# A change to a kernel

A Trainium2 kernel in raw Bass. Each change is traced through the code before it is run; then its result is given, and at the end why.

## The inputs

The reference program's inputs, by name, type and shape:

~~~text
x: float32 [8, 128, 256]
ctx_2048: float32 [8, 128, 256]
mask_BxS2_bk0: bool [8, 128]
L0_attn_W_attn: float32 [256, 768]
L0_attn_W_proj: float32 [256, 256]
L0_attn_lambda_q1: float32 [256]
L0_attn_lambda_k1: float32 [256]
L0_attn_lambda_q2: float32 [256]
L0_attn_lambda_k2: float32 [256]
L0_xattn_W_fc: float32 [256, 256]
L0_xattn_b_fc: float32 [256]
L0_xattn_W_q: float32 [256, 256]
L0_xattn_b_q: float32 [256]
L0_xattn_W_k: float32 [256, 256]
L0_xattn_b_k: float32 [256]
L0_xattn_W_v: float32 [256, 256, 1, 1]
L0_xattn_b_v: float32 [256]
L0_ffn_ln1_w: float32 [256]
L0_ffn_ln2_w: float32 [256]
L0_ffn_kv_d_w: float32 [256, 64]
L0_ffn_q_d_w: float32 [256, 64]
L0_ffn_k_u_w: float32 [64, 128]
L0_ffn_v_u_w: float32 [64, 256]
L0_ffn_q_u_w: float32 [64, 128]
L0_ffn_rope_k_w: float32 [256, 128]
L0_ffn_rope_q_w: float32 [64, 128]
L0_ffn_o_w: float32 [256, 256]
L0_ffn_sh_gate: float32 [256, 128]
L0_ffn_sh_up: float32 [256, 128]
L0_ffn_sh_down: float32 [128, 256]
L0_ffn_r_gate: float32 [7, 256, 128]
L0_ffn_r_up: float32 [7, 256, 128]
L0_ffn_r_down: float32 [7, 128, 256]
L0_ffn_router_w: float32 [256, 7]
L0_ffn_router_b: float32 [7]
L1_attn_Wq: float32 [256, 256]
L1_attn_Wk: float32 [256, 256]
L1_attn_Wv: float32 [256, 256]
L1_attn_Wo: float32 [256, 256]
L1_attn_gamma: float32 [16]
L1_attn_beta: float32 [16]
L1_ffn_router_w: float32 [64, 256]
L1_ffn_gate_up_proj: float32 [64, 128, 256]
L1_ffn_down_proj: float32 [64, 256, 64]
L1_ffn_shared_gate_w: float32 [64, 256]
L1_ffn_shared_up_w: float32 [64, 256]
L1_ffn_shared_down_w: float32 [256, 64]
L1_ffn_shared_expert_gate_w: float32 [1, 256]
~~~

## The kernel

This version passes the check below. Parts that the changes do not touch are left out, as marked.

~~~python
from contextlib import ExitStack
import numpy as np
import concourse.bass as bass
from concourse import mybir
F32 = mybir.dt.float32
BF16 = mybir.dt.bfloat16
U8 = mybir.dt.uint8
ALU = mybir.AluOpType
ACT = mybir.ActivationFunctionType
AX_X = mybir.AxisListType.X
P = 128
NB = 8
D = 256
KC = D // P
NH = 16
HD = D // NH
EPS = 1e-5
# ... lines 18 to 34 left out
class Phase:
    total = {}
    def __init__(self, name, fires, turns=NB):
        self.name, self.fires = name, fires
        self.base = dict(Phase.total)
        for s, n in fires.items():
            Phase.total[s] = Phase.total.get(s, 0) + n * turns
def build(nc, t_in, out):
    Phase.total = {}
    common = {"xcur": 1, "xt_ps": 1, "xt_sb": 1}
    attn = dict(common, qk_ps=1, v_ps=1, va_sb=1, mv_sb=1, s_ps=2, o_ps=1, rec=1, o_sb=1,
                z_sb=1)
    norm = dict(bst=1, bag=1, bve=1, bpw=1, x_out=1)
    soft = dict(attn, mx=2, sub=2, exp=2, pt_ps=4, pt_a=2, pt_d=2)
    proj = dict(ot_ps=1, ot_sb=1, pr_ps=1)
    ATTN0 = Phase("attn0", dict(soft, **norm, qk_a=1, **proj))
    XATTN0 = Phase("xattn0", dict(soft, **norm, qk_a=1, rf_ps=1, rf_sb=1, rn_ps=1, xbv=1, x_ref=1))
    MLA0 = Phase("mla0", dict(soft, rms_v=1, rms_e=1, rms_p=1, xc0=1, lat_ps=1, lat_sb=1, rope_a=1, rope_b=1, raw_p=1,
# ... lines 53 to 66 stand in the diff
            return ctx.enter_context(nc.sbuf_tensor(name, shape, dt))
        def sem(name):
            return ctx.enter_context(nc.semaphore(name))
        X = sb("X", [P, NB, D])
        H = sb("H", [P, NB, D])
        CTX = sb("CTX", [P, NB, D])
        CTXT = sb("CTXT", [P, KC, NB, P])
        HT = sb("HT", [P, KC, NB, P])
        VA = sb("VA", [P, NB, NH, HD + 1])
        W = {n: sb(n, [P, c]) for n, c in WEIGHTS.items()}
        R = {n: sb("row_" + n, [P, c]) for n, c in ROWS.items()}
# ... lines 78 to 81 left out
        VALID = sb("VALID", [P, NB])
# ... lines 83 to 85 left out
        neghalf = sb("neghalf", [P, 32])
# ... lines 87 to 91 left out
        xT = sb("xT", [P, KC, P])
# ... lines 93 to 99 left out
        SM = sb("SM", [P, NH, P])
        PR = sb("PR", [P, NH, P])
        PT = sb("PT", [P, NH, P])
        mx = sb("mx", [P, NH])
        rec = sb("rec", [P, NH])
        O = sb("O", [P, D])
        OT = sb("OT", [P, KC, P])
        z = sb("z", [P, D])
        bst = sb("bst", [P, 6])
# ... lines 109 to 114 stand in the diff
        fms = sb("fms", [P, 4, 2 * NH])
        lg = sb("lg", [P, E1])
# ... lines 117 to 131 left out
        S = ctx.enter_context(nc.psum_tensor("S", [P, 2048], F32))
# ... lines 133 to 139 left out
        sems = {n: sem("s_" + n) for n in names}
# ... lines 141 to 146 left out
        s_gu, s_sil, s_h0, s_hid, s_dn = sem("s_gu"), sem("s_sil"), sem("s_h0"), sem("s_hid"), sem("s_dn")
        WGROUP = {"w0_qk": "a", "w0_v": "a", "w0_o": "a", "wx_fc": "b", "wx_q": "b", "wx_k": "b", "wx_v": "b",
# ... lines 149 to 158 stand in the diff
            eng.wait_ge(sems[s], v)
        s_apart = {"dve": sem("s_apart_dve"), "pool": sem("s_apart_pool")}
        def apart(eng, who):
            eng.sem_inc(s_apart[who], 1)
        def at(buf, i):
            return buf[:, i, :] if isinstance(i, int) else buf[:, bass.ds(i, 1), :]
# ... lines 165 to 173 left out
        MOES = {
# ... lines 175 to 182 left out
        def _(sp):
# ... lines 184 to 201 left out
            def moe(name, which):
                m = MOES[name]
                dr, u0, n_blocks = m["dram"], m["u0"], m["n"]
# ... lines 205 to 207 left out
                def load_b(n, slot):
# ... lines 209 to 211 left out
                    first = isinstance(n, int) and n == 0
# ... lines 213 to 217 left out
                if which == 1:
                    sp.wait_ge(s_dn, u0)
                load_w(0, 0)
                load_w(1, 1)
                with sp.Fori(0, NB) as i:
                    wait(sp, m["prev"], "cbt_sb", i, 1)
                    sp.dma_start(dr[:, bass.ds(i * P, P)], cbT[0:m["cols"], bass.ds(i, 1), :]).then_inc(s_cbd[which], 16)
                sp.wait_ge(s_cbd[which], 16 * NB)
                load_b(0, 0)
                load_b(1, 1)
                with sp.Fori(0, (n_blocks - 2) // 2) as j:
                    for k in range(2):
                        sp.wait_ge(s_dn, j * 4 + (u0 + 2 + 2 * k))
                        load_w(j * 2 + (2 + k), k)
                        load_b(j * 2 + (2 + k), k)
                if n_blocks % 2:
                    sp.wait_ge(s_dn, u0 + 2 * (n_blocks - 2))
                    load_w(n_blocks - 1, 0)
                    load_b(n_blocks - 1, 0)
# ... lines 237 to 268 stand in the diff
            pool.memset(VA[:, :, :, HD:HD + 1], 1.0).then_inc(s_pinit, 1)
            for j in range(9):
# ... lines 271 to 275 left out
            pool.wait_ge(s_cst, 16)
            pool.wait_ge(s_pinit, N_INIT)
# ... lines 278 to 288 stand in the diff
                if "rms_v" in ph.fires:
                    wait(pool, ph, "rms_v", i)
                    wait(pool, ph, "xcur", i)
                    pool.tensor_copy(xraw[:, :], at(src, i)).then_inc(sems["xc0"], 1)
                    power(ph, i, "rms_e", "rms_p", rms[:, 2:3], rms[:, 1:2])
                    wait(pool, ph, "rms_p", i, 1)
                    apart(pool, "pool")
# ... lines 296 to 301 stand in the diff
                        pool.tensor_copy(HT[:, :, i, :], xT[:, :, :]).then_inc(sems["ht"], 1)
                    else:
                        pool.tensor_copy(HT[:, :, bass.ds(i, 1), :], xT[:, :, :]).then_inc(sems["ht"], 1)
                    return
                if ph is XATTN1:
                    return
                if ph is XATTN0:
                    if isinstance(i, int) and i == 0:
# ... lines 310 to 312 left out
                    pool.tensor_tensor(at(X, i), at(X, i), R["bv"][:, :], ALU.add).then_inc(sems["xbv"], 1)
                if ph is MLA0:
                    wait(pool, ph, "rope_b", i, 1)
                    wait(pool, ph, "s_ps", i)
                    wait(pool, ph, "mv_sb", i)
                    pool.tensor_tensor(stat[:, :, :], rope1[:, 0:KC, :], rope2[:, 0:KC, :], ALU.add)
                    pool.tensor_tensor(raw[:, :, :], rope1[:, KC:2 * KC, :], rope2[:, KC:2 * KC, :], ALU.add).then_inc(sems["raw_p"], 1)
                    wait(pool, ph, "raw_p", i, 1)
                elif ph is ATTN1:
                    power(ph, i, "fm_e", "fm_p", fms[:, 3, :], fms[:, 2, :], 2 * NH)
                    return
                else:
                    wait(pool, ph, "qk_a", i, 1)
                masked(ph, i)
# ... lines 327 to 336 stand in the diff
                wait(pool, ph, "s_ps", i)
                pool.tensor_tensor(
                    mv[:, :, :, :],
# ... lines 340 to 360 stand in the diff
                if ph.name in XT_SCALE:
                    if ph is ROUTE0:
                        wait(act, ph, "ht", i)
                    for k in range(KC):
                        c_ = XT_SCALE[ph.name] + k
                        ins = act.activation(xT[:, k, :], src[:, k, :], ACT.Copy, scale=col(c_))
                    ins.then_inc(sems["xt_sb"], 1)
# ... lines 368 to 373 stand in the diff
                    wait(act, ph, "lg_sb", i, 1)
                    if ph is ROUTE0:
                        act.activation(ex[:, 0:E0], lg[:, 0:E0], ACT.Exp, scale=-1.0).then_inc(sems["lg_e"], 1)
                    else:
                        wait(act, ph, "r2", i, 1)
                        act.activation(ex[:, 0:64], lg[:, 0:64], ACT.Exp, bias=rsm[:, 0:1])
                        act.activation(ex[:, 64:65], lg[:, 64:65], ACT.Exp, scale=-1.0).then_inc(sems["lg_e"], 1)
                    return
                if ph is XATTN1:
# ... lines 383 to 391 left out
                if ph in (ATTN0, XATTN0):
                    wait(act, ph, "qk_ps", i, 1)
                    wait(act, ph, "mv_sb", i)
                    wait(act, ph, "s_ps", i)
                    if ph is ATTN0:
# ... lines 397 to 399 left out
                        act.activation(stat[:, :, :], t0[:, 0:KC, :], ACT.Copy, scale=qscale[:, 0:1]).then_inc(sems["qk_a"], 1)
                    else:
# ... lines 402 to 405 left out
                        ins.then_inc(sems["qk_a"], 1)
                if ph is ATTN1:
                    wait(act, ph, "fm_c", i, 1)
                    act.activation(fm2[:, :, :], fm1[:, :, :], ACT.Square).then_inc(sems["fm_q"], 1)
                wait(act, ph, "v_ps", i, 1)
                dst = VA[:, i, :, 0:HD] if isinstance(i, int) else VA[:, bass.ds(i, 1), :, 0:HD]
# ... lines 412 to 425 stand in the diff
                    wait(act, ph, "mv_sb", i)
# ... lines 427 to 432 stand in the diff
                    if ph is ATTN1:
                        wait(act, ph, "o_ps", i)
                        act.activation(PT[:, hs, :], SM[:, hs, :], ACT.Square, scale=0.25).then_inc(sems["exp"], 1)
                    else:
                        wait(act, ph, "pt_ps", i)
                        act.activation(PR[:, hs, :], SM[:, hs, :], ACT.Exp,
                                       scale=1.0 if ph is ATTN0 else 0.25).then_inc(sems["exp"], 1)
            def c(ph, i):
                if ph in (ROUTE0, ROUTE1):
                    n = E0 if ph is ROUTE0 else E1
                    wait(act, ph, "cbt_ps", i, 1)
                    dst = cbT[0:n, i, :] if isinstance(i, int) else cbT[0:n, bass.ds(i, 1), :]
                    act.activation(dst, OB[0:n, 0:P], ACT.Copy).then_inc(sems["cbt_sb"], 1)
                    return
                if ph is XATTN1:
                    wait(act, ph, "pt_ps", i, 1)
                    act.activation(PT[:, 0, :], T[0][:, 0:P], ACT.Copy).then_inc(sems["pt_a"], 1)
                    return
                if ph is ATTN1:
                    return
# ... lines 453 to 459 stand in the diff
            def experts(m, name):
                u0 = m["u0"]
                def unit(half, u):
                    act.wait_ge(s_gu, u + 1)
                    if not isinstance(u, int) or u >= 2:
                        act.wait_ge(s_h0, u - 1)
                    act.activation(sil[half][:, :], T[half][:, :], ACT.Silu).then_inc(s_sil, 1)
                unit(0, u0)
                unit(1, u0 + 1)
                with act.Fori(0, (m["n"] - 1) // 2) as j:
                    for k in range(4):
                        unit(k % 2, j * 4 + (u0 + 2 + k))
                if m["n"] % 2 == 0:
# ... lines 473 to 479 stand in the diff
            dve.tensor_copy(identb[:, :], ident).then_inc(s_init, 1)
            dve.tensor_copy(negb[:, :], CONST[:, C_NEG:C_NEG + P]).then_inc(s_init, 1)
            dve.wait_ge(s_row, 16 * len(ROWS))
            lr = R["lam"][:, :].rearrange("p (a n) -> p a n", a=4)
            for j in range(2):
                if j:
                    dve.wait_ge(s_lam, 1)
                dve.tensor_tensor_reduce(out=junk[:, :], in0=lr[:, 2 * j, :], in1=lr[:, 2 * j + 1, :], scale=1.0,
                                         scalar=0.0, op0=ALU.mult, op1=ALU.add,
                                         accum_out=lam[:, j:j + 1]).then_inc(s_lam, 1)
            dve.wait_ge(s_lame, 1)
            dve.tensor_tensor(lam[:, 4:5], lam[:, 2:3], lam[:, 3:4], ALU.subtract).then_inc(s_lam, 1)
            dve.wait_ge(s_lam, 3)
            c8 = float(8 ** -0.5)
            dve.tensor_scalar(lam[:, 5:6], lam[:, 4:5], 0.2, -c8, ALU.add, ALU.mult).then_inc(s_init, 1)
# ... lines 495 to 508 stand in the diff
                    dve.tensor_tensor(at(X, i), M[:, 0:D], at(X, i), ALU.add).then_inc(sems["x_ref"], 1)
                if ph is MLA0:
                    wait(dve, ph, "qk_ps", i, 1)
                    wait(dve, ph, "raw_p", i)
                    for s, tb, cc, dst in ((0, T[0], C_COS, rope1), (1, T[1], C_SIN, rope2)):
                        dve.tensor_tensor(dst[:, :, :], tb[:, :].rearrange("p (k t) -> p k t", t=P),
                                          CONST[:, cc:cc + P].unsqueeze(1).to_broadcast([P, 2 * KC, P]),
                                          ALU.mult).then_inc(sems["rope_a" if s == 0 else "rope_b"], 1)
                if ph is ATTN1:
                    feature_map(ph, i)
                if ph is ROUTE0:
                    route0(ph, i)
                if ph is ROUTE1:
                    route1(ph, i)
# ... lines 523 to 571 left out
                dve.tensor_copy(lg[:, :], M[:, 256:256 + E1]).then_inc(sems["lg_sb"], 1)
# ... lines 573 to 591 left out
            def b(ph, i):
                if ph in (ROUTE0, ROUTE1):
                    return
                if ph is XATTN1:
                    def row(m_):
                        return at(m_, i)
                    if isinstance(i, int) and i == 0:
                        dve.wait_ge(s_mk2, 1)
                    wait(dve, ph, "s_ps", i, 1)
                    wait(dve, ph, "exp", i)
                    dve.tensor_tensor(SM[:, 2, :], S[:, 0:P], row(MK), ALU.mult).then_inc(sems["mk_a"], 1)
                    wait(dve, ph, "mk_a", i, 1)
                    dve.tensor_tensor(SM[:, 3, :], SM[:, 2, :], row(MKN), ALU.add).then_inc(sems["mk_b"], 1)
                    wait(dve, ph, "mk_b", i, 1)
                    dve.tensor_reduce(mx[:, 0:1], SM[:, 3, :], AX_X, ALU.max).then_inc(sems["mxr"], 1)
                    wait(dve, ph, "mxr", i, 1)
                    dve.tensor_scalar(SM[:, 1, :], SM[:, 3, :], mx[:, 0:1], None, ALU.subtract).then_inc(sems["mx"], 1)
                    return
                for h in range(2):
                    hs = slice(8 * h, 8 * h + 8)
                    s_in = S[:, 1024 * h:1024 * h + 1024].rearrange("p (h t) -> p h t", h=8)
                    wait(dve, ph, "s_ps", i, h + 1)
                    if ph is ATTN1:
                        wait(dve, ph, "exp", i)
                        dve.tensor_tensor(SM[:, hs, :], s_in, tri.unsqueeze(1).to_broadcast([P, 8, P]),
                                          ALU.mult).then_inc(sems["sub"], 1)
                        continue
                    dve.tensor_reduce(mx[:, hs], s_in, AX_X, ALU.max).then_inc(sems["mx"], 1)
                    wait(dve, ph, "mx", i, h + 1)
                    wait(dve, ph, "exp", i)
# ... lines 622 to 628 stand in the diff
                        wait(dve, ph, "pt_ps", i, q + 1)
                        dve.tensor_copy(PT[:, 4 * q:4 * q + 4, :], T[1][:, :]).then_inc(sems["pt_d"], 1)
                ob = OB[:, 0:NH * (HD + 1)].rearrange("p (h d) -> p h d", h=NH)
                wait(dve, ph, "o_ps", i, 1)
                den = ob[:, :, HD:HD + 1]
                if ph is ATTN1:
                    dve.tensor_scalar(mx[:, :], den, EPS, None, ALU.add).then_inc(sems["ze"], 1)
                    wait(dve, ph, "ze", i, 1)
                    den = mx[:, :]
                dve.reciprocal(rec[:, :], den).then_inc(sems["rec"], 1)
                wait(dve, ph, "rec", i, 1)
                wait(dve, ph, "z_sb", i)
                dve.tensor_tensor(O[:, :].rearrange("p (h d) -> p h d", h=NH), ob[:, :, 0:HD],
                                  rec[:, :].unsqueeze(2).to_broadcast([P, NH, HD]), ALU.mult).then_inc(sems["o_sb"], 1)
            def layernorm(ph, i):
                wait(dve, ph, "z_sb", i, 1)
                dve.bn_stats(bst[:, :], z[:, :]).then_inc(sems["bst"], 1)
                wait(dve, ph, "bst", i, 1)
                apart(dve, "dve")
                dve.bn_aggr(bag[:, :], bst[:, :]).then_inc(sems["bag"], 1)
                wait(dve, ph, "bag", i, 1)
# ... lines 650 to 656 stand in the diff
                if ph is XATTN0:
                    wait(dve, ph, "o_sb", i, 1)
# ... lines 659 to 668 stand in the diff
                elif ph is ATTN0:
                    wait(dve, ph, "pr_ps", i, 1)
                    dve.scalar_tensor_tensor(z[:, :], in0=OB[:, 0:D], scalar=OUT0, in1=at(X, i),
                                             op0=ALU.mult, op1=ALU.add).then_inc(sems["z_sb"], 1)
                elif ph is MLA0:
                    wait(dve, ph, "pr_ps", i, 1)
                    dve.tensor_tensor(at(H, i), OB[:, 0:D], at(X, i), ALU.add).then_inc(sems["z_sb"], 1)
# ... lines 676 to 683 stand in the diff
                layernorm(ph, i)
            def experts(m, name):
                u0 = m["u0"]
                ub = [M, OB]
                def unit(half, u, slot, k):
                    dve.wait_ge(s_sil, u + 1)
                    if not isinstance(u, int) or u >= 2:
                        dve.wait_ge(s_hid, u - 1)
                        dve.wait_ge(s_dn, u - 1)
                    dve.scalar_tensor_tensor(hid0[half][:, :], in0=ub[half][:, :], scalar=m["scale"],
                                             in1=sil[half][:, :], op0=ALU.mult, op1=ALU.mult).then_inc(s_h0, 1)
                    dve.wait_ge(s_blk[slot], landed(dve, name, k))
                    dve.wait_ge(s_h0, u + 1)
                    dve.tensor_tensor(hid[half][:, :], hid0[half][:, :], wb[slot][:, 512 * half:512 * half + 512],
                                      ALU.mult).then_inc(s_hid, 1)
                unit(0, u0, 0, 1)
                unit(1, u0 + 1, 0, 1)
                with dve.Fori(0, (m["n"] - 1) // 2) as j:
                    for k in range(4):
                        slot = 1 - k // 2
                        unit(k % 2, j * 4 + (u0 + 2 + k), slot, j + (1 if slot else 2))
                if m["n"] % 2 == 0:
# ... lines 706 to 719 stand in the diff
            def mm(out_, lhsT, rhs, start=True, stop=True, **kw):
                return pe.matmul(out_, lhsT, rhs, start=start, stop=stop, **kw)
            def over_k(out_, lhsT, rhs):
# ... lines 723 to 738 stand in the diff
                if ph in (ROUTE0, ROUTE1):
                    n = E0 if ph is ROUTE0 else E1
                    w = wv("w_rt0" if ph is ROUTE0 else "w_rt1")
                    if first:
                        pe.wait_ge(s_w["d" if ph is ROUTE0 else "e"], NW["d" if ph is ROUTE0 else "e"])
# ... lines 744 to 749 stand in the diff
                        pe.wait_ge(s_w["a"], NW["a"])
                    w, v = wv("w0_qk"), wv("w0_v")
                    for c in range(4):
                        ins = over_k(t0[:, c, :], lambda k: w[:, k, c * P:c * P + P], lambda k: xT[:, k, :])
                    ins.then_inc(sems["qk_ps"], 1)
                if ph is XATTN0:
                    if first:
# ... lines 757 to 759 left out
                    cx = CTXT[:, :, i, :] if isinstance(i, int) else CTXT[:, :, bass.ds(i, 1), :]
                    if not first:
                        wait(pe, ph, "qk_a", i)
# ... lines 763 to 796 left out
                if ph is ATTN1:
                    if first:
                        pe.wait_ge(s_w["e"], NW["e"])
                    w, v = wv("w1_qk"), wv("w1_v")
# ... lines 801 to 821 stand in the diff
                        pe.wait_ge(s_init, 2)
                else:
# ... lines 824 to 831 stand in the diff
                        mm(bank, identb[:, :], negb[:, :].unsqueeze(1).to_broadcast([P, 4, P]), stop=False)
# ... lines 833 to 843 stand in the diff
                    wait(pe, ph, "exp", i, 1)
                    pe.transpose(T[0][:, 0:P], PR[:, 0, :], ident).then_inc(sems["pt_ps"], 1)
                    cx = CTX[:, i, :] if isinstance(i, int) else CTX[:, bass.ds(i, 1), :]
                    if isinstance(i, int):
                        pe.wait_ge(s_ctx, 16)
                    wait(pe, ph, "pt_a", i, 1)
                    wait(pe, ph, "z_sb", i)
                    if 1:
                        mm(OB[:, 0:D], PT[:, 0, :], cx).then_inc(sems["pr_ps"], 1)
                    return
                def pv(q):
                    if ph is ATTN1:
                        wait(pe, ph, "exp", i, q // 2 + 1)
# ... lines 857 to 863 left out
                wait(pe, ph, "z_sb", i)
                if ph is ATTN1:
                    wait(pe, ph, "va_sb", i, 1)
# ... lines 867 to 869 left out
                for q in range(4):
# ... lines 871 to 877 stand in the diff
                        ins = pe.transpose(T[q % 2][:, h * P:h * P + P], PR[:, 4 * q + h, :], ident)
                    ins.then_inc(sems["pt_ps"], 1)
                    if q >= 1:
                        if q == 1:
# ... lines 882 to 913 stand in the diff
            def experts(m, name):
                u0, n_blocks, prev = m["u0"], m["n"], m["prev"]
                ub = [M, OB]
                wait(pe, prev, "ht", NB)
                wait(pe, prev, "lg_sb", NB)
                wait(pe, prev, "cbt_sb", NB)
                wait(pe, m["ph"], "z_sb", 0)
                wait(pe, m["ph"], "sub", 0)
                wait(pe, m["ph"], "mk_a", 0)
# ... lines 923 to 943 left out
                with pe.Fori(0, (n_blocks - 1) // 2) as j:
                    for k in range(4):
                        slot, half = 1 - k // 2, k % 2
                        u = j * 4 + (u0 + 2 + k)
                        gate_up(half, u, slot, j + (1 if slot else 2))
                        down(1 - half, j * 4 + (u0 + 1 + k), (0, 1, 1, 0)[k])
                if n_blocks % 2 == 0:
                    u = u0 + 2 * (n_blocks - 1)
# ... lines 952 to 954 left out
                    down(0, u, 1)
# ... lines 956 to 962 stand in the diff
    c[:, C_ID:C_ID + P] = p == t
# ... lines 964 to 978 left out
def kernel(**inputs):
# ... lines 980 to 987 left out
    half = HD // 2
# ... lines 989 to 1052 left out
~~~

## The check

Each version is built for the chip and then run in the instruction-level simulator with its race detector on. The run must end, and the outputs must be finite and agree with the reference within bounds. A version can fail by a data race, a semaphore race, a deadlock, NaN or inf, wrong values, a read of memory that it has not written, or a refusal by the build. The simulator fills memory that was never written with NaN and refuses most reads of bytes that still belong to an earlier tile.

## Change 1, to the kernel above

~~~diff
--- before.py
+++ after.py
@@ -53,14 +53,14 @@
                               xh=1, **proj))
     ROUTE0 = Phase("route0", dict(common, rms_v=1, rms_e=1, rms_p=1, xc0=1, ht=1, lg_ps=1, lg_sb=1, lg_e=1, r1=1, r2=1, r3=1,
                                   r4=1, r5=1, r6=1, cb=1, cbt_ps=1, cbt_sb=1))
-    MOE0 = Phase("moe0", dict(z_sb=1, bst=1, bag=1, bve=1, bpw=1, x_out=1))
+    MOE0 = Phase("moe0", dict(z_sb=8, bst=8, bag=8, bve=2, bpw=2, x_out=8), turns=1)
     ATTN1 = Phase("attn1", dict(attn, **norm, fm_g=1, fm_b=1, fm_s=1, fm_c=1, fm_q=1, fm_v=1, fm_e=1, fm_p=1, fm_y=1, yt_ps=1,
                                 qk_a=1, sub=2, exp=2, ze=1, **proj))
     XATTN1 = Phase("xattn1", dict(common, s_ps=1, mk_a=1, mk_b=1, mxr=1, mx=1, exp=1, pt_ps=1, pt_a=1, pr_ps=1, rec=1, rv=1,
                                   z_sb=1, bst=1, bag=1, bve=1, bpw=1, x_out=1))
     ROUTE1 = Phase("route1", dict(common, ht=1, lg_ps=1, lg_sb=1, lg_e=1, r1=1, r2=1, r3=1, r4=1, r5=1, r6=1, r7=1,
                                   cb=1, cbt_ps=1, cbt_sb=1))
-    MOE1 = Phase("moe1", dict(z_sb=1, bst=1, bag=1, bve=1, bpw=1, x_out=1))
+    MOE1 = Phase("moe1", dict(z_sb=8, bst=8, bag=8, bve=2, bpw=2, x_out=8), turns=1)
     ctx = ExitStack()
     with ctx:
         def sb(name, shape, dt=F32):
@@ -109,6 +109,11 @@
         bag = sb("bag", [P, 2])
         bve = sb("bve", [P, 1])
         rstd = sb("rstd", [P, 1])
+        Z = H
+        bst8 = sb("bst8", [P, NB, 6])
+        bag8 = sb("bag8", [P, NB, 2])
+        bve8 = sb("bve8", [P, NB])
+        rstd8 = sb("rstd8", [P, NB])
         rms = sb("rms", [P, 4])
         fm1 = sb("fm1", [P, 2 * NH, HD])
         fm2 = sb("fm2", [P, 2 * NH, HD])
@@ -149,10 +154,12 @@
                   "cols": "b", "wm_lat": "c", "wm_kx": "c", "wm_kr": "c", "wm_up": "c", "wm_qr": "c", "wm_o": "c",
                   "w_rt0": "d", "w1_qk": "e", "w1_v": "e", "w1_o": "e", "w_rt1": "e"}
         NW = {g: 16 * sum(1 for v in WGROUP.values() if v == g) for g in "abcde"}
-        def wait(eng, ph, s, i, k=0):
+        def wait(eng, ph, s, i, k=0, past=False):
             per = ph.fires.get(s, 0)
-            if per == 0 and not isinstance(i, int):
+            if per == 0 and (k or not (isinstance(i, int) or past)):
                 return
+            if per == 0:
+                i = 0
             v = ph.base.get(s, 0) + per * i + k
             if isinstance(v, int) and v <= 0:
                 return
@@ -237,32 +244,27 @@
             moe("moe0", 0)
             moe("moe1", 1)
             with sp.Fori(0, NB) as i:
-                wait(sp, MOE1, "x_out", i, 1)
+                sp.wait_ge(sems["x_out"], i + (MOE1.base["x_out"] + 1))
                 sp.dma_start(out.rearrange("b t d -> t b d")[:, bass.ds(i, 1), :], X[:, bass.ds(i, 1), :]).then_inc(s_out, 16)
             sp.wait_ge(s_out, 16 * NB)
-        def walk(eng, a, b, c, d, experts=None, last=None):
+        def walk(turn, eng, experts=None, last=None):
             for name, chain in (("moe0", [ATTN0, XATTN0, MLA0, ROUTE0]), ("moe1", [ATTN1, XATTN1, ROUTE1])):
-                prev = None
-                for ph in chain:
-                    a(ph, 0)
-                    if prev is not None:
-                        c(prev, NB - 1)
-                        d(prev, NB - 1)
-                    b(ph, 0)
-                    with eng.Fori(1, NB) as i:
-                        a(ph, i)
-                        c(ph, i - 1)
-                        d(ph, i - 1)
-                        b(ph, i)
-                    prev = ph
-                c(prev, NB - 1)
-                d(prev, NB - 1)
+                turn(None, None, (chain[0], 0))
+                for n, ph in enumerate(chain):
+                    prev, nxt = (chain[n - 1] if n else None), (chain[n + 1] if n + 1 < len(chain) else None)
+                    turn((ph, 0), (prev, NB - 1) if prev else None, (ph, 1))
+                    first = 2 if ph in (ATTN0, ROUTE0) else 1
+                    if first == 2:
+                        turn((ph, 1), (ph, 0), (ph, 2))
+                    with eng.Fori(first, NB - 1) as i:
+                        turn((ph, i), (ph, i - 1), (ph, i + 1))
+                    turn((ph, NB - 1), (ph, NB - 2), (nxt, 0) if nxt else None)
+                turn(None, (chain[-1], NB - 1), None)
                 m = MOES[name]
                 if experts is not None:
                     experts(m, name)
                 if last is not None:
-                    with eng.Fori(0, NB) as i:
-                        last(m["ph"], i)
+                    last(m["ph"])
         @block.gpsimd
         def _(pool):
             pool.memset(neghalf[:, :], -0.5).then_inc(s_pinit, 1)
@@ -278,11 +280,11 @@
             def power(ph, i, s_in, s_out_, out_, in_, n=1):
                 wait(pool, ph, s_in, i, 1)
                 pool.tensor_tensor(out_, in_, neghalf[:, 0:n], ALU.pow).then_inc(sems[s_out_], 1)
-            def a(ph, i):
+            def a0(ph, i):
                 src = H if ph is ROUTE0 else X
                 if ph is ATTN0:
                     pool.wait_ge(s_x0, 16)
-                    if not isinstance(i, int):
+                    if not isinstance(i, int) or i >= 2:
                         pool.wait_ge(s_x1, 16)
                 wait_src(ph, i)
                 wait(pool, ph, "xt_ps", i)
@@ -296,6 +298,7 @@
                     pool.tensor_scalar(xcur[:, :], xraw[:, :], rms[:, 2:3], None, ALU.mult).then_inc(sems["xcur"], 1)
                 else:
                     pool.tensor_copy(xcur[:, :], at(src, i)).then_inc(sems["xcur"], 1)
+            def a1(ph, i):
                 if ph in (ROUTE0, ROUTE1):
                     wait(pool, ph, "xt_sb", i, 1)
                     if isinstance(i, int):
@@ -327,10 +330,13 @@
             def wait_src(ph, i):
                 before = {"xattn0": ATTN0, "mla0": XATTN0, "attn1": MOE0, "xattn1": ATTN1, "route1": XATTN1}
                 if ph.name in before:
-                    wait(pool, before[ph.name], "x_out", i, 1)
+                    if ph is ATTN1:
+                        pool.wait_ge(sems["x_out"], MOE0.base["x_out"] + 1 + i)
+                    else:
+                        wait(pool, before[ph.name], "x_out", i, 1)
                 if ph is ROUTE0:
                     wait(pool, MLA0, "xh", i, 1)
-            def d(ph, i):
+            def d2(ph, i):
                 if "bve" in ph.fires:
                     power(ph, i, "bve", "bpw", rstd[:, :], bve[:, :])
             def masked(ph, i):
@@ -340,21 +346,32 @@
                     raw[:, :, :].unsqueeze(2).to_broadcast([P, KC, 4, P]),
                     CONST[:, C_MASK:C_MASK + 4].unsqueeze(1).unsqueeze(3).to_broadcast([P, KC, 4, P]),
                     ALU.mult).then_inc(sems["mv_sb"], 1)
-            def b(ph, i):
+            def y(ph, i):
                 if ph is ATTN1:
                     wait(pool, ph, "qk_a", i, 1)
                     masked(ph, i)
-            def c(ph, i):
-                pass
-            walk(pool, a, b, c, d, last=d)
+            def last(ph):
+                for h in range(2):
+                    wait(pool, ph, "bve", 0, h + 1)
+                    pool.tensor_tensor(rstd8[:, 4 * h:4 * h + 4], bve8[:, 4 * h:4 * h + 4], neghalf[:, 0:4],
+                                       ALU.pow).then_inc(sems["bpw"], 1)
+            def turn(now, before, after):
+                if now:
+                    a1(*now)
+                if after:
+                    a0(*after)
+                if now:
+                    y(*now)
+                if before:
+                    d2(*before)
+            walk(turn, pool, last=last)
         @block.scalar
         def _(act):
             act.wait_ge(s_lam, 2)
             act.activation(lam[:, 2:4], lam[:, 0:2], ACT.Exp).then_inc(s_lame, 1)
             act.wait_ge(s_cst, 16)
-            def a(ph, i):
-                first = isinstance(i, int) and i == 0
-                if first and ph is XATTN0:
+            def a0(ph, i):
+                if isinstance(i, int) and ph is XATTN0:
                     act.wait_ge(s_w["b"], NW["b"])
                 wait(act, ph, "xt_ps", i, 1)
                 src = M[:, 0:D].rearrange("p (k t) -> p k t", k=KC)
@@ -368,6 +385,8 @@
                 else:
                     wait(act, ph, "ht", i)
                     act.activation(xT[:, :, :], src, ACT.Copy).then_inc(sems["xt_sb"], 1)
+            def a1(ph, i):
+                first = isinstance(i, int) and i == 0
                 t0 = T[0][:, :].rearrange("p (k t) -> p k t", t=P)
                 t1 = T[1][:, :].rearrange("p (k t) -> p k t", t=P)
                 if ph in (ROUTE0, ROUTE1):
@@ -412,14 +431,7 @@
                 if first:
                     act.wait_ge(s_pinit, N_INIT)
                 act.activation(dst, M[:, 256:512].rearrange("p (h d) -> p h d", h=NH), ACT.Copy).then_inc(sems["va_sb"], 1)
-            def b(ph, i):
-                if ph in (ROUTE0, ROUTE1):
-                    return
-                if ph is XATTN1:
-                    wait(act, ph, "mx", i, 1)
-                    wait(act, ph, "pt_ps", i)
-                    act.activation(PR[:, 0, :], SM[:, 1, :], ACT.Exp, scale=1.0 / 16, accum_out=rec[:, 0:1]).then_inc(sems["exp"], 1)
-                    return
+            def y(ph, i):
                 if ph is ATTN1:
                     t1 = T[1][:, :].rearrange("p (k t) -> p k t", t=P)
                     wait(act, ph, "yt_ps", i, 1)
@@ -427,6 +439,14 @@
                     wait(act, ph, "s_ps", i)
                     act.activation(raw[:, :, :], t1[:, 0:KC, :], ACT.Copy)
                     act.activation(stat[:, :, :], t1[:, KC:2 * KC, :], ACT.Copy).then_inc(sems["qk_a"], 1)
+            def b(ph, i):
+                if ph in (ROUTE0, ROUTE1):
+                    return
+                if ph is XATTN1:
+                    wait(act, ph, "mx", i, 1)
+                    wait(act, ph, "pt_ps", i)
+                    act.activation(PR[:, 0, :], SM[:, 1, :], ACT.Exp, scale=1.0 / 16, accum_out=rec[:, 0:1]).then_inc(sems["exp"], 1)
+                    return
                 for h in range(2):
                     wait(act, ph, "sub", i, h + 1)
                     hs = slice(8 * h, 8 * h + 8)
@@ -453,7 +473,7 @@
                 for q in (0, 2):
                     wait(act, ph, "pt_ps", i, q + 1)
                     act.activation(PT[:, 4 * q:4 * q + 4, :], T[0][:, :], ACT.Copy).then_inc(sems["pt_a"], 1)
-            def d(ph, i):
+            def d1(ph, i):
                 if "ot_ps" in ph.fires:
                     wait(act, ph, "ot_ps", i, 1)
                     act.activation(OT[:, :, :], M[:, 0:D], ACT.Copy).then_inc(sems["ot_sb"], 1)
@@ -473,7 +493,20 @@
                     u = u0 + 2 * (m["n"] - 1)
                     unit(0, u)
                     unit(1, u + 1)
-            walk(act, a, b, c, d, experts)
+            def turn(now, before, after):
+                if now:
+                    a1(*now)
+                if before:
+                    c(*before)
+                if after:
+                    a0(*after)
+                if now:
+                    y(*now)
+                if before:
+                    d1(*before)
+                if now:
+                    b(*now)
+            walk(turn, act, experts)
         @block.vector
         def _(dve):
             dve.wait_ge(s_cst, 16)
@@ -495,14 +528,14 @@
             dve.wait_ge(s_init, 3)
             dve.scalar_tensor_tensor(qscale[:, :], in0=CONST[:, C_SEL + 1:C_SEL + 2], scalar=lam[:, 5:6],
                                      in1=CONST[:, C_SEL:C_SEL + 1], op0=ALU.mult, op1=ALU.add).then_inc(s_lam, 1)
-            def a(ph, i):
-                first = isinstance(i, int) and i == 0
+            def a0(ph, i):
                 if "rms_v" in ph.fires:
                     wait(dve, ph, "xc0", i, 1)
                     dve.tensor_tensor_reduce(out=junk[:, :], in0=xraw[:, :], in1=xraw[:, :], scale=1.0, scalar=0.0,
                                              op0=ALU.mult, op1=ALU.add, accum_out=rms[:, 0:1]).then_inc(sems["rms_v"], 1)
                     wait(dve, ph, "rms_v", i, 1)
                     dve.tensor_scalar(rms[:, 1:2], rms[:, 0:1], 1.0 / D, EPS, ALU.mult, ALU.add).then_inc(sems["rms_e"], 1)
+            def a1(ph, i):
                 if ph is XATTN0:
                     wait(dve, ph, "rn_ps", i, 1)
                     wait(dve, ph, "xbv", i, 1)
@@ -622,7 +655,15 @@
                     dve.tensor_tensor(SM[:, hs, :], s_in, mx[:, hs].unsqueeze(2).to_broadcast([P, 8, P]),
                                       ALU.subtract).then_inc(sems["sub"], 1)
             def c(ph, i):
-                if ph in (ROUTE0, ROUTE1, XATTN1):
+                if ph in (ROUTE0, ROUTE1):
+                    return
+                if ph is XATTN1:
+                    wait(dve, ph, "exp", i, 1)
+                    wait(dve, ph, "z_sb", i)
+                    dve.reciprocal(rec[:, 1:2], rec[:, 0:1]).then_inc(sems["rec"], 1)
+                    wait(dve, ph, "rec", i, 1)
+                    v = VALID[:, i:i + 1] if isinstance(i, int) else VALID[:, bass.ds(i, 1)]
+                    dve.tensor_tensor(rec[:, 2:3], rec[:, 1:2], v, ALU.mult).then_inc(sems["rv"], 1)
                     return
                 if ph is not ATTN1:
                     for q in (1, 3):
@@ -650,7 +691,7 @@
                 dve.tensor_scalar(bve[:, :], bag[:, 1:2], EPS, None, ALU.add).then_inc(sems["bve"], 1)
                 wait(dve, ph, "bpw", i, 1)
                 dve.tensor_scalar(at(X, i), z[:, :], bag[:, 0:1], rstd[:, 0:1], ALU.subtract, ALU.mult).then_inc(sems["x_out"], 1)
-            def d(ph, i):
+            def d2(ph, i):
                 if ph in (ROUTE0, ROUTE1):
                     return
                 wait(dve, ph, "x_out", i)
@@ -659,10 +700,6 @@
                     dve.tensor_tensor(z[:, :], O[:, :], at(X, i), ALU.add).then_inc(sems["z_sb"], 1)
                 elif ph is XATTN1:
                     wait(dve, ph, "pr_ps", i, 1)
-                    dve.reciprocal(rec[:, 1:2], rec[:, 0:1]).then_inc(sems["rec"], 1)
-                    wait(dve, ph, "rec", i, 1)
-                    v = VALID[:, i:i + 1] if isinstance(i, int) else VALID[:, bass.ds(i, 1)]
-                    dve.tensor_tensor(rec[:, 2:3], rec[:, 1:2], v, ALU.mult).then_inc(sems["rv"], 1)
                     wait(dve, ph, "rv", i, 1)
                     dve.scalar_tensor_tensor(z[:, :], in0=OB[:, 0:D], scalar=rec[:, 2:3], in1=at(X, i),
                                              op0=ALU.mult, op1=ALU.add).then_inc(sems["z_sb"], 1)
@@ -676,8 +713,6 @@
                     wait(dve, ph, "z_sb", i, 1)
                     dve.tensor_tensor(at(X, i), at(H, i), at(X, i), ALU.add).then_inc(sems["xh"], 1)
                     return
-                elif ph in (MOE0, MOE1):
-                    dve.tensor_tensor(z[:, :], S[:, bass.ds(i * D, D)], at(X, i), ALU.add).then_inc(sems["z_sb"], 1)
                 else:
                     wait(dve, ph, "pr_ps", i, 1)
                     dve.tensor_tensor(z[:, :], OB[:, 0:D], at(X, i), ALU.add).then_inc(sems["z_sb"], 1)
@@ -706,14 +741,43 @@
                     u = u0 + 2 * (m["n"] - 1)
                     unit(0, u, 1, m["n"] // 2)
                     unit(1, u + 1, 1, m["n"] // 2)
-                dve.wait_ge(s_dn, u0 + 2 * m["n"])
                 if name == "moe0":
                     dve.wait_ge(s_mk, 16)
                     dve.tensor_copy(MK[:, :, :].rearrange("p b t -> p (b t)"), MKU[:, :].bitcast(U8)).then_inc(s_init, 1)
                     dve.wait_ge(s_init, 4)
                     dve.tensor_reduce(VALID[:, :], MK[:, :, :], AX_X, ALU.max)
                     dve.tensor_scalar(MKN[:, :, :], MK[:, :, :], -NEG, NEG, ALU.mult, ALU.add).then_inc(s_mk2, 1)
-            walk(dve, a, b, c, d, experts, d)
+            def last(ph):
+                m = MOES[ph.name]
+                for h in range(2):
+                    dve.wait_ge(s_dn, m["u0"] + 2 * m["n"] - 1 + h)
+                    for i in range(4 * h, 4 * h + 4):
+                        dve.tensor_tensor(Z[:, i, :], S[:, i * D:i * D + D], X[:, i, :], ALU.add).then_inc(sems["z_sb"], 1)
+                    wait(dve, ph, "z_sb", 0, 4 * h + 4)
+                    for i in range(4 * h, 4 * h + 4):
+                        dve.bn_stats(bst8[:, i, :], Z[:, i, :]).then_inc(sems["bst"], 1)
+                    wait(dve, ph, "bst", 0, 4 * h + 4)
+                    for i in range(4 * h, 4 * h + 4):
+                        dve.bn_aggr(bag8[:, i, :], bst8[:, i, :]).then_inc(sems["bag"], 1)
+                    wait(dve, ph, "bag", 0, 4 * h + 4)
+                    dve.tensor_scalar(bve8[:, 4 * h:4 * h + 4], bag8[:, 4 * h:4 * h + 4, 1], EPS, None, ALU.add).then_inc(sems["bve"], 1)
+                for h in range(2):
+                    wait(dve, ph, "bpw", 0, h + 1)
+                    for i in range(4 * h, 4 * h + 4):
+                        dve.tensor_scalar(X[:, i, :], Z[:, i, :], bag8[:, i, 0:1], rstd8[:, i:i + 1],
+                                          ALU.subtract, ALU.mult).then_inc(sems["x_out"], 1)
+            def turn(now, before, after):
+                if now:
+                    a1(*now)
+                if before:
+                    c(*before)
+                if after:
+                    a0(*after)
+                if now:
+                    b(*now)
+                if before:
+                    d2(*before)
+            walk(turn, dve, experts, last)
         @block.tensor
         def _(pe):
             pe.wait_ge(s_cst, 16)
@@ -723,16 +787,16 @@
                 for k in range(KC):
                     ins = mm(out_, lhsT(k), rhs(k), start=(k == 0), stop=(k == KC - 1))
                 return ins
-            def a(ph, i):
-                first = isinstance(i, int) and i == 0
+            def a0(ph, i):
                 wait(pe, ph, "xcur", i, 1)
                 wait(pe, ph, "va_sb", i)
-                if ph is XATTN1 or ph in (ROUTE0, ROUTE1):
-                    wait(pe, ph, "lg_sb", i)
+                wait(pe, ph, "lg_sb", i)
                 wait(pe, ph, "xt_sb", i)
                 for k in range(KC):
                     ins = pe.transpose(M[:, k * P:k * P + P], xcur[:, k * P:k * P + P], ident)
                 ins.then_inc(sems["xt_ps"], 1)
+            def a1(ph, i):
+                first = isinstance(i, int) and i == 0
                 t0 = T[0][:, :].rearrange("p (k t) -> p k t", t=P)
                 t1 = T[1][:, :].rearrange("p (k t) -> p k t", t=P)
                 wait(pe, ph, "xt_sb", i, 1)
@@ -744,6 +808,11 @@
                     over_k(M[:, 256:256 + n], lambda k: xT[:, k, :], lambda k: w[:, k, :]).then_inc(sems["lg_ps"], 1)
                     return
                 if ph is XATTN1:
+                    cx = CTXT[:, :, i, :] if isinstance(i, int) else CTXT[:, :, bass.ds(i, 1), :]
+                    wait(pe, ph, "mk_a", i)
+                    if first:
+                        wait(pe, ph, "sub", i)
+                    over_k(S[:, 0:P], lambda k: xT[:, k, :], lambda k: cx[:, k]).then_inc(sems["s_ps"], 1)
                     return
                 if ph is ATTN0:
                     if first:
@@ -801,21 +870,16 @@
                     over_k(T[0][:, :], lambda k: xT[:, k, :], lambda k: w[:, k, :]).then_inc(sems["qk_ps"], 1)
                 src = rT[:, KC:2 * KC, :] if ph is XATTN0 else xT[:, :, :]
                 over_k(M[:, 256:512], lambda k: src[:, k, :], lambda k: v[:, k, :]).then_inc(sems["v_ps"], 1)
-            def b(ph, i):
-                if ph in (ROUTE0, ROUTE1):
-                    return
-                if ph is XATTN1:
-                    cx = CTXT[:, :, i, :] if isinstance(i, int) else CTXT[:, :, bass.ds(i, 1), :]
-                    wait(pe, ph, "mk_a", i)
-                    wait(pe, ph, "sub", i)
-                    over_k(S[:, 0:P], lambda k: xT[:, k, :], lambda k: cx[:, k]).then_inc(sems["s_ps"], 1)
-                    return
+            def y(ph, i):
                 if ph is ATTN1:
                     wait(pe, ph, "fm_y", i, 1)
                     y = fm1[:, :, :].rearrange("p h d -> p (h d)")
                     for c in range(4):
                         ins = pe.transpose(T[1][:, c * P:c * P + P], y[:, c * P:c * P + P], ident)
                     ins.then_inc(sems["yt_ps"], 1)
+            def b(ph, i, half):
+                if ph in (ROUTE0, ROUTE1, XATTN1):
+                    return
                 wait(pe, ph, "mv_sb", i, 1)
                 if ph is MLA0:
                     if isinstance(i, int) and i == 0:
@@ -824,8 +888,8 @@
                     wait(pe, ph, "qk_a", i, 1)
                 wait(pe, ph, "sub", i)
                 if ph is ATTN1 and isinstance(i, int):
-                    wait(pe, MOE0, "z_sb", NB)
-                for j in range(4):
+                    wait(pe, MOE0, "z_sb", 1)
+                for j in (2 * half, 2 * half + 1):
                     c, r = j // 2, 64 * (j % 2)
                     bank = S[:, 512 * j:512 * j + 512]
                     if ph is MLA0:
@@ -833,11 +897,12 @@
                     ins = mm(bank, stat[r:r + 64, c, :], mv[r:r + 64, c, :, :], start=ph is not MLA0)
                     if j % 2:
                         ins.then_inc(sems["s_ps"], 1)
-            def c(ph, i):
+            def c(ph, i, now):
                 if ph in (ROUTE0, ROUTE1):
                     n = E0 if ph is ROUTE0 else E1
                     wait(pe, ph, "cb", i, 1)
                     wait(pe, ph, "cbt_sb", i)
+                    wait(pe, ph, "z_sb", i, past=True)
                     pe.transpose(OB[0:n, 0:P], cbs[:, 0:n], ident).then_inc(sems["cbt_ps"], 1)
                     return
                 if ph is XATTN1:
@@ -871,7 +936,7 @@
                     if q % 2 == 0:
                         wait(pe, ph, "exp", i, q // 2 + 1)
                     if q == 0:
-                        c_free(ph, i)
+                        free(now)
                     if q >= 2:
                         wait(pe, ph, "pt_d" if q % 2 else "pt_a", i, 1)
                     for h in range(4):
@@ -882,32 +947,26 @@
                             wait(pe, ph, "va_sb", i, 1)
                         pv(q - 1)
                 pv(3)
-            def c_free(ph, i):
-                if isinstance(i, int) and i == NB - 1:
-                    nxt = {"attn0": XATTN0, "xattn0": MLA0}.get(ph.name)
-                    if nxt is XATTN0:
-                        wait(pe, nxt, "qk_a", 0, 1)
-                    if nxt is MLA0:
-                        wait(pe, nxt, "rope_b", 0, 1)
-                    return
-                wait(pe, ph, "qk_a", i + 1, 1)
-                wait(pe, ph, "rope_b", i + 1, 1)
-            def d(ph, i):
+            def free(now):
+                if now:
+                    ph, i = now
+                    wait(pe, ph, "qk_a", i, 1)
+                    wait(pe, ph, "rope_b", i, 1)
+            def d1(ph, i, after):
                 if "ot_ps" not in ph.fires:
                     return
-                last = isinstance(i, int) and i == NB - 1
-                if not last:
-                    wait(pe, ph, "va_sb", i + 1, 1)
-                elif ph is ATTN0:
-                    wait(pe, XATTN0, "va_sb", 0, 1)
-                elif ph is MLA0:
-                    wait(pe, ROUTE0, "lg_sb", 0, 1)
-                elif ph is ATTN1:
-                    wait(pe, XATTN1, "xt_sb", 0, 1)
+                if after:
+                    wait(pe, *after_xt(after))
                 wait(pe, ph, "o_sb", i, 1)
                 for k in range(KC):
                     ins = pe.transpose(M[:, k * P:k * P + P], O[:, k * P:k * P + P], ident)
                 ins.then_inc(sems["ot_ps"], 1)
+            def after_xt(after):
+                ph, i = after
+                return ph, "xt_sb", i, 1
+            def d2(ph, i):
+                if "ot_ps" not in ph.fires:
+                    return
                 w = wv({"attn0": "w0_o", "mla0": "wm_o", "attn1": "w1_o"}[ph.name])
                 wait(pe, ph, "ot_sb", i, 1)
                 over_k(OB[:, 0:D], lambda k: OT[:, k, :], lambda k: w[:, k, :]).then_inc(sems["pr_ps"], 1)
@@ -956,7 +1015,23 @@
                     down(1, u + 1, 1)
                 else:
                     down(1, u0 + 2 * n_blocks - 1, 0)
-            walk(pe, a, b, c, d, experts)
+            def turn(now, before, after):
+                if now:
+                    a1(*now)
+                if before:
+                    c(*before, now)
+                if after:
+                    a0(*after)
+                if now:
+                    y(*now)
+                    b(*now, 0)
+                if before:
+                    d1(*before, after)
+                if now:
+                    b(*now, 1)
+                if before:
+                    d2(*before)
+            walk(turn, pe, experts)
 def constants():
     c = np.zeros((P, C_END), np.float32)
     p, t = np.arange(P)[:, None], np.arange(P)[None, :]
~~~

### Trace

1. Hunks, in order.
   - MOE phases: `z_sb`, `bst`, `bag`, `x_out` fire 8 and `bve`, `bpw` fire 2, with `turns=1`.
   - New SBUF buffers `bst8`, `bag8`, `bve8`, `rstd8`, and `Z = H`.
   - `wait` gains `past` and returns when `per == 0` and `k` is set.
   - SP waits on `x_out` directly.
   - `walk` calls `turn(now, before, after)`.
   - Pool, ACT, DVE and PE bodies split into a0/a1/y/b/c/d.
   - XATTN1's S matmul moves to PE `a1`, and its reciprocal to DVE `c`.
   - PE `b` runs in halves, with `d1` between them.
   - Layernorm after the experts becomes a batch of four.

2. Does `walk` cover each turn once? The opening call gives a0(0). Then come (0, prev 7, 1), for ATTN0/ROUTE0 (1, 0, 2), the loop to 6, and (7, 6, next 0). A last call drains `before`=7. Every part sees 0..7 once.

3. Do the counts agree? MOE0 adds 8 to `z_sb` and 2 to `bve`. `wait(dve, ph, "z_sb", 0, 4 * h + 4)` is base+4, then base+8. `wait(pe, MOE0, "z_sb", 1)` is base+8·1, all of S read. ATTN1's pool wait is base+1+i, and batch i is the (i+1)-th `x_out`. SP uses the same form. `bve` and `bpw` go to base+1 and base+2 on both sides. Consistent.

4. xT is single. Does ACT `a0(i+1)` overwrite it under PE's reads of turn i? It waits `xt_ps` at i+2, whose transposes PE issues after `a1(i)`. The Trainium skill's TensorE page states that matmuls start and complete in program order, so xT(i) has been read, XATTN1's S matmul included. The pool's copy of xT into HT is covered by `wait(act, ph, "ht", i)` in ROUTE. Closed.

5. Bank M. PE `a0(i+1)` waits `va_sb`, `lg_sb` and `xt_sb` at i+1, hence the reads of turn i. `d1(i-1)` waits `xt_sb` of `after` before writing M[:,0:256]; `d2` waits `ot_sb` before the next turn's `a1` writes M. At ROUTE0 turn 0, `a0(ROUTE0,1)` has already waited `lg_sb` base+1, so DVE's logits read has ended before MLA0's last `d1`. XATTN0's `x_ref` read of M[:,0:D] is ordered in left-out lines. The printed v matmul writes the same bank at the end of `a1`, before the new `a0`, so the refinement matmul and its guard also precede it.

6. T banks. `free(now)` waits `qk_a` and `rope_b` of turn i before softmax transposes. Can it block ATTN1, whose `qk_a` comes from the later `y`? ATTN1 is first in its chain, so `now`=ATTN1 only meets `before`=ATTN1 or none, and ATTN1's branch in `c` begins before the q loop; its three following lines are left out, but ATTN1 fires no `pt_ps`, so those transposes are not for it. For ROUTE0, `per` is 0 with k=1, so the wait returns. PE `y(i)` writes T[1] after `b(i-1)` waited `mv_sb`, which follows `qk_a(i-1)`. Closed.

7. Deadlock, MLA0 turn i.
   - Pool a1 gives `mv_sb(i)`, then a0(i+1) waits `rms_e` from DVE a0(i+1).
   - DVE reaches that after `c(i-1)`, which needs PE `c(i-1)`. That needs exp of the previous turn and `rope_b(i)` from DVE a1.
   - PE then takes a0(i+1), `b(i,0)`, `d1(i-1)` on `o_sb(i-1)`, `b(i,1)`.
   - DVE `b(i)` gets both halves. ACT reaches `d1`, then `b`, and PE `d2` and DVE `d2` follow.

   No cycle. In ATTN1, DVE a1(i) exchanges with ACT a1 and pool a1 before PE `y`, then ACT `y`, pool `y`, PE `b`. This also advances.

8. XATTN1. At turn 0, PE `a1` waits `sub` at its base (per 0, int), so ATTN1's S reads are done; later turns wait `mk_a(i-1)`. Does ACT's `accum_out=rec[:,0:1]` of i+1 hit DVE's reciprocal of i? DVE `c(i)` precedes `b(i+1)`, which gives the `mx` ACT waits for, and `c` itself waits `rec`. `rec[:,2:3]` is read by z(i), and the next rewrite waits `z_sb`. ATTN1's rec use at 7 precedes DVE `b(XATTN1,0)`. Ordered.

9. OB. PE `c` waits `z_sb` at i. ROUTE0's transpose into OB waits the base through `past=True`, with i replaced by 0, which covers MLA0's last residual read. DVE `d2(MLA0,7)` runs in turn ROUTE0 0, PE `c(ROUTE0,0)` in turn 1. No cycle.

10. Expert tail. DVE reads S columns 0..1023, banks 0 and 1, after `s_dn` ≥ u0+2n-1. The only unit left is half 1. `down`'s body is left out; the halves of 512 and the 4·h split put half 1 in banks 2 and 3. Half 1 is read after u0+2n. The skill's PSUM page makes only the same bank and quadrant collide, so the early read is clean. The removed `s_dn` wait guarded the old tail's reads of S; `last` now waits `s_dn` itself, and the mask work on MK does not touch S.

11. `Z = H`: H's last pool reader is ROUTE0's `xraw` copy, followed by `xc0`, which DVE waits on in a0. After MOE0, ROUTE1 reads X, so nothing needs the old H. Z, bst8, bag8 and bve8 are each waited on before their next read, rstd8 through `bpw`. All are SBUF operands of legal shape; the pow takes [P,4] three times. `apart` is absent before `bn_aggr`, yet the `bst` wait carries the data order.

12. New integer turns. The weight waits still come at or before first use. The pool now waits `s_x1` only for i ≥ 2, where i=1 formerly waited it; whether `s_x0` covers X[:,1,:] is in the left-out SP lines. That is a risk, not a finding. ACT `a1` no longer has `src`; its printed lines do not use it.

13. Space: 48+16+8+8 elements, 320 bytes a partition. Small.

14. Weighing: the riskiest new access is the read of S banks 0-1 while the last down matmul runs, closed by the `s_dn` wait and the bank split. The open point is `s_x0`'s reach. No printed line shows a failure, so the forecast is a pass.

Verdict before the run: it passes the check (chance of passing: 72 in 100).

### Result

The version passed the check.

## Why change 1 passed

A near version failed with a data race:

~~~text
RaceCondition: Single-core race (core 0)
WRITE(rec) without proper synchronization with prior op READ(rec) which is DVE instruction #663, but this WRITE is only synchronized with DVE instructions through #662.
Prior Instruction I-2224 : DVE Reciprocal wait:S[s_pr_ps]>=R[DVE_tmp_2221] out=[dt.float32@rec_set+1:[[16, 128], [1, 1]]] in=[dt.float32@rec_set:[[16, 128], [1, 1]]]  update:S[s_rec]++1
Current Instruction I-1240 : ACT Activation wait:S[s_pt_ps]>=R[Activation_tmp_1228] out=[dt.float32@PR_set:[[2048, 128], [1, 128]], dt.float32@rec_set:[[16, 128], [1, 1]]] in=[dt.float32@SM_set+128:[[2048, 128], [1, 128]], 0, 0.0625, 0] func=ActivationFunctionType.Exp  update:S[s_exp]++1
~~~

From that version to this one:

~~~diff
--- before.py
+++ after.py
@@ -656,5 +656,13 @@
                                       ALU.subtract).then_inc(sems["sub"], 1)
             def c(ph, i):
-                if ph in (ROUTE0, ROUTE1, XATTN1):
+                if ph in (ROUTE0, ROUTE1):
+                    return
+                if ph is XATTN1:
+                    wait(dve, ph, "exp", i, 1)
+                    wait(dve, ph, "z_sb", i)
+                    dve.reciprocal(rec[:, 1:2], rec[:, 0:1]).then_inc(sems["rec"], 1)
+                    wait(dve, ph, "rec", i, 1)
+                    v = VALID[:, i:i + 1] if isinstance(i, int) else VALID[:, bass.ds(i, 1)]
+                    dve.tensor_tensor(rec[:, 2:3], rec[:, 1:2], v, ALU.mult).then_inc(sems["rv"], 1)
                     return
                 if ph is not ATTN1:
@@ -693,8 +701,4 @@
                 elif ph is XATTN1:
                     wait(dve, ph, "pr_ps", i, 1)
-                    dve.reciprocal(rec[:, 1:2], rec[:, 0:1]).then_inc(sems["rec"], 1)
-                    wait(dve, ph, "rec", i, 1)
-                    v = VALID[:, i:i + 1] if isinstance(i, int) else VALID[:, bass.ds(i, 1)]
-                    dve.tensor_tensor(rec[:, 2:3], rec[:, 1:2], v, ALU.mult).then_inc(sems["rv"], 1)
                     wait(dve, ph, "rv", i, 1)
                     dve.scalar_tensor_tensor(z[:, :], in0=OB[:, 0:D], scalar=rec[:, 2:3], in1=at(X, i),
~~~

The easiest place to break was `rec[:, 0:1]` in XATTN1. ACT writes it as `accum_out` of the Exp in `b(i)`, and DVE's `dve.reciprocal(rec[:, 1:2], rec[:, 0:1])` reads it. ACT's Exp waits only on `mx` of its own turn and `pt_ps` of earlier turns.

In the near version the reciprocal stood in DVE `d2`, which `turn` calls after `b(*now)`. DVE therefore issued the `mx` increment for turn i before it read rec for turn i-1, so `mx` ordered nothing after that read. The message shows this: the ACT write of `rec_set` is synchronized with DVE only through #662, and the Reciprocal that waits on `s_pr_ps` is #663.

In this version the reciprocal and the `rv` multiply stand in `c`, called before `b(*now)`. The multiply follows `wait(dve, ph, "rec", i, 1)`, and the later `mx` increment is reached only past that wait, so ACT's `wait(act, ph, "mx", i, 1)` covers the read. `wait(dve, ph, "exp", i, 1)` replaces `pr_ps` as the guard that the sum has been written. `wait(dve, ph, "z_sb", i)` keeps `rec[:, 2:3]` until the previous z has read it. The deciding order comes from the code and the message.

The trace in hindsight. The forecast was right. Step 8 decided it: it names `accum_out=rec[:,0:1]` against the reciprocal, and closes it by `c(i)` preceding `b(i+1)`, the `mx` wait and the `rec` wait. That is the near version's race.

Step 2 is false in "Then come (0, prev 7, 1)": for the first phase of a chain `prev` is None, so `before` is None; only later phases get 7 of the previous phase.

Steps 5, 6 and 10 rested partly on left-out lines: the XATTN0 refinement, three lines of PE `c`, and the body of `down`, whose bank split was inferred. Step 12 left `s_x0` open. The pass settles these doubts for the simulator only; a chip run is not run.

To carry over. When a software pipeline's stages are reordered, check each single buffer shared by two engines: the consumer's read must complete before the increment that releases the producer's next write, including an `accum_out` side output.
